# Audio tower: token mixer, rotary attention, ternary and FP4 feed-forward layers

A Trainium2 kernel in raw Bass, and a series of changes to it. Each change is traced through the code, then its result is given.

`audio_tower` runs `token_mixer`, `attention` and `feed_forward` one after another, passing activations through the HBM tensors `h[i]`. In each stage every engine has its own instruction stream; `loop_pairs` unrolls the first and last tiles (groups of four tiles in `feed_forward`) in Python and runs the middle as a runtime loop over tile pairs, with many buffers indexed by the tile's parity `u`. In `token_mixer` each of 32 tiles holds four sequences: the scalar engine computes exponentials `prob` and high parts `phi`, gpsimd and vector subtract to get the low parts `plo`, and the tensor engine accumulates the products in `bankA` and `bankB`. `attention` stages its weights before the loop, splitting `wstage` and `wostage` into a high part (index 0) and a remainder (index 1). Inside a stage, order between engines and DMAs comes from semaphores; in the loops their awaited counts grow with the tile number, while set-up counts such as `w_ready` are fixed.

## The inputs

The reference program's inputs, by name, type and shape:

~~~text
x: float32 [128, 96, 512]
L0_attn_wq: float32 [512, 512]
L0_attn_wk: float32 [128, 512]
L0_attn_wv: float32 [128, 512]
L0_attn_wo: float32 [512, 512]
L0_ffn_w1: float32 [1365, 512]
L0_ffn_w3: float32 [1365, 512]
L0_ffn_w2: float32 [512, 1365]
L1_attn_Wq: float32 [512, 512]
L1_attn_Wk: float32 [512, 128]
L1_attn_Wv: float32 [512, 128]
L1_attn_Wo: float32 [512, 512]
L1_ffn_gate_up_packed: int32 [2816, 64]
L1_ffn_gate_up_scales: float16 [4, 2816]
L1_ffn_down_packed: int32 [512, 176]
L1_ffn_down_scales: float16 [11, 512]
~~~

## The kernel

This version passes the check below. Parts that the changes do not touch are left out, as marked.

~~~python
import numpy as np
import concourse.bass as bass
from concourse import mybir
from contextlib import ExitStack
F32 = mybir.dt.float32
F16 = mybir.dt.float16
BF16 = mybir.dt.bfloat16
I32 = mybir.dt.int32
ALU = mybir.AluOpType
ACT = mybir.ActivationFunctionType
AX = mybir.AxisListType
def loop_pairs(eng, step, first, loop_from, loop_to, last):
    for n in range(first, loop_from):
        step(n // 2, n % 2)
    with eng.Fori(loop_from // 2, loop_to // 2) as k:
        step(k, 0)
        step(k, 1)
    for n in range(loop_to, last):
        step(n // 2, n % 2)
def wait(eng, sem, count):
    if not isinstance(count, int) or count > 0:
        eng.wait_ge(sem, count)
def wait_alone(eng, passed, sem, count):
    if not isinstance(count, int) or count > 0:
        eng.wait_ge(sem, count)
        if not isinstance(count, int):
            eng.sem_inc(passed, 1)
def semaphores(nc, ctx, prefix):
    made = []
    def make(name):
        made.append(nc.alloc_semaphore(prefix + name))
        return made[-1]
# ... lines 33 to 37 left out
def inside(t, tiles):
    return not isinstance(t, int) or 0 <= t < tiles
def token_mixer(nc, x, ident_dram, h_dram, SEQS=128):
    C, T = x.shape[1] // 3, x.shape[2]
    P = 128
    B = P // C
    NT = T // P
    TILES = SEQS // B
    SCALE = float(C) ** -0.5
    PARTS = 3
    KS = PARTS * C
    KM = KS + 2
    W = C + 1
    SLOTS = B * NT
    LEAD, LAG = 8, 12
    with ExitStack() as ctx:
        sb = lambda name, shape, dt: ctx.enter_context(nc.sbuf_tensor(name, shape, dt))
# ... lines 55 to 71 left out
        s1 = ctx.enter_context(nc.psum_tensor("tm_s1", [P, 2, T], F32))
        s2 = ctx.enter_context(nc.psum_tensor("tm_s2", [P, 2, 2, T], F32))
        bankA = ctx.enter_context(nc.psum_tensor("tm_bankA", [P, 512], F32))
        bankB = ctx.enter_context(nc.psum_tensor("tm_bankB", [P, 512], F32))
        sums = [bank[:, 0:2 * NT * W].rearrange("p (b i w) -> p b i w", b=2, i=NT) for bank in (bankA, bankB)]
        vT = bankA[:, :].rearrange("p (j n) -> p j n", j=NT)
        tokT = bankB[:, :].rearrange("p (j n) -> p j n", j=NT)
        ident_in = sem("tm_ident_in")
        ones_set = sem("tm_ones_set")
        qk_in = [sem(f"tm_qk_in{i}") for i in range(2)]
        v_in = [sem(f"tm_v_in{i}") for i in range(2)]
        xhi_done, xlo_done = sem("tm_xhi_done"), sem("tm_xlo_done")
        phi_done = sem("tm_phi_done")
        plo_done, plo_pool = sem("tm_plo_done"), sem("tm_plo_pool")
        vlo_done = sem("tm_vlo_done")
        sp_passed = sem("tm_sp_passed")
        stacked = [[sem(f"tm_stacked{u}{b}") for b in range(B)] for u in range(2)]
        vt_ready = sem("tm_vt_ready")
        v_ready = sem("tm_v_ready")
        s1_ready = sem("tm_s1_ready")
        max_done = sem("tm_max_done")
        mt_ready = sem("tm_mt_ready")
        mhi_done = sem("tm_mhi_done")
        mrow_done = sem("tm_mrow_done")
        mrow_in = sem("tm_mrow_in")
# ... lines 97 to 104 left out
        FIRST, FROM, TO, LAST = -4, 4, (TILES - 3) // 2 * 2, TILES + 2
        VALUES_AT, TOKENS_AT, MAXIMA_AT = 6, 14, 10
        block = ctx.enter_context(nc.Block())
        @block.sync
        def _(sp):
            sp.dma_start(ident[:, :], ident_dram).then_inc(ident_in, 16)
            def load(t, u):
                if inside(t, TILES):
                    wait_alone(sp, sp_passed, xlo_done, t - 1)
                    for part in range(2):
                        sp.dma_start(xqk[u][:, part, :], x[bass.ds(t * B, B)][:, part * C:(part + 1) * C, :])\
                            .then_inc(qk_in[u], 16)
            def load_values(t, u):
                if inside(t, TILES):
                    wait_alone(sp, sp_passed, vt_ready, t - 1)
                    sp.dma_start(xv[u][:, :], x[bass.ds(t * B, B)][:, 2 * C:3 * C, :]).then_inc(v_in[u], 16)
            def store(t, u):
                if inside(t, TILES):
                    wait_alone(sp, sp_passed, htok_ready, t + 1)
                    sp.dma_start(h_dram[bass.ds(t * P, P), :], htok[u][:, :]).then_inc(stored[u], 16)
            def stack(t, u, b):
                if inside(t, TILES):
                    wait_alone(sp, sp_passed, xlo_done, t + 1)
                    wait_alone(sp, sp_passed, s2_ready, 8 * (t - 2) + 2 * b + 2)
                    c = slice(b * C, (b + 1) * C)
                    for g, (lo, hi) in enumerate(((0, 2), (0, 3), (1, 2))):
                        sp.dma_start(qk[u][g * C:(g + 1) * C, :, b, :],
                                     xs[u][c, lo:hi + 1:hi - lo, :]).then_inc(stacked[u][b], 16)
            def maxima(t, u):
                if inside(t, TILES):
                    wait_alone(sp, sp_passed, mrow_done, t + 1)
                    for part in range(2):
                        sp.dma_start(qk[u][KS + part:KS + part + 1, 0, :, :]
                                     .rearrange("o b (i t) -> o (b i) t", i=NT),
                                     mrow[:, part, :]).then_inc(mrow_in, 16)
            def step(k, u):
                n = 2 * k + u
                load(n + 4, u)
                load_values(n + 1, 1 - u)
                store(n - 2, u)
                stack(n + 2, u, 0)
                stack(n + 2, u, 1)
                stack(n + 2, u, 2)
                maxima(n + 1, 1 - u)
                stack(n + 2, u, 3)
            loop_pairs(sp, step, FIRST, FROM, TO, LAST)
            for u in range(2):
                sp.wait_ge(stored[u], 16 * (TILES // 2))
        @block.gpsimd
        def _(pool):
            def x_lo(t, u):
                if inside(t, TILES):
                    wait(pool, xhi_done, t + 1)
                    pool.tensor_tensor(xs[u][:, 1:4:2, :], xqk[u][:, :, :], xs[u][:, 0:4:2, :],
                                       ALU.subtract).then_inc(xlo_done, 1)
            def probs_lo(t, b):
                if inside(t, TILES):
                    for j in range(1, 3):
                        wait(pool, phi_done, 8 * t + 2 * b + j)
                        pool.tensor_tensor(plo[b][:, j, :], prob[b][:, j, :], phi[b][:, j, :],
                                           ALU.subtract).then_inc(plo_pool, 1)
            def step(k, u):
                n = 2 * k + u
                for b in range(B):
                    if b == 1:
                        x_lo(n + 3, 1 - u)
                    probs_lo(n, b)
            loop_pairs(pool, step, FIRST, FROM, TO, LAST)
        @block.scalar
        def _(act):
            def x_hi(t, u, half):
                if inside(t, TILES):
                    wait(act, qk_in[u], 32 * (half + 1))
                    for b in range(B):
                        wait(act, stacked[u][b], 48 * half)
                    nc.scalar.copy(xs[u][:, 0:4:2, :], xqk[u][:, :, :]).then_inc(xhi_done, 1)
            def values_in(t, u):
                if inside(t, TILES):
                    wait(act, vt_ready, t + 1)
                    wait(act, pv_done, 4 * (t - 1))
                    if isinstance(t, int) and t < 2:
                        wait(act, ones_set, 6)
                    nc.scalar.copy(vhi[u][:, 1:NT, :, 0:C], vT[:, 1:NT, :].rearrange("p j (b c) -> p j b c", b=B))\
                        .then_inc(v_ready, 1)
                    nc.scalar.copy(v[u][:, :, 0:C], vT[:, 0, :].rearrange("p (b c) -> p b c", b=B))\
                        .then_inc(v_ready, 1)
            def exps(t, b, h):
                if inside(t, TILES):
                    wait(act, s2_ready, 8 * t + 2 * b + h + 1)
                    if h == 0:
                        wait(act, pv_done, 4 * (t - 1) + b + 1)
                    nc.scalar.activation(prob[b][:, 2 * h:2 * h + 2, :], s2[:, h, :, :], ACT.Exp,
                                         scale=SCALE).then_inc(exp_done, 1)
            def probs_hi(t, b, h):
                if inside(t, TILES):
                    tiles = slice(2, 4) if h else slice(1, 2)
                    wait(act, exp_done, 8 * t + 2 * b + h + 1)
                    nc.scalar.copy(phi[b][:, tiles, :], prob[b][:, tiles, :]).then_inc(phi_done, 1)
            def tokens_out(t, u, half):
                if inside(t, TILES):
                    wait(act, htr_done, t + 1)
                    wait(act, stored[u], 16 * half)
                    nc.scalar.copy(htok[u][:, :], bankB[:, :]).then_inc(htok_ready, 1)
            def step(k, u):
                n = 2 * k + u
                exps(n, 0, 0)
                probs_hi(n - 1, 3, 1)
                exps(n, 0, 1)
                probs_hi(n, 0, 0)
                x_hi(n + 3, 1 - u, k + 1 + u)
                exps(n, 1, 0)
                probs_hi(n, 0, 1)
                values_in(n, u)
                exps(n, 1, 1)
                probs_hi(n, 1, 0)
                exps(n, 2, 0)
                probs_hi(n, 1, 1)
                exps(n, 2, 1)
                probs_hi(n, 2, 0)
                exps(n, 3, 0)
                probs_hi(n, 2, 1)
                exps(n, 3, 1)
                probs_hi(n, 3, 0)
                tokens_out(n - 1, 1 - u, k + (u - 1) // 2)
            loop_pairs(act, step, FIRST, FROM, TO, LAST)
        @block.vector
        def _(dve):
            for u in range(2):
                dve.memset(qk[u][KS:KM, 1, :, :], 1.0).then_inc(ones_set, 1)
                dve.memset(v[u][:, :, C:W], 1.0).then_inc(ones_set, 1)
                dve.memset(vhi[u][:, :, :, C:W], 1.0).then_inc(ones_set, 1)
            def maxes(t, u, m):
                if inside(t, TILES):
                    wait(dve, s1_ready, SLOTS * t + m + 1)
                    if m == 0:
                        wait(dve, mt_ready, t - 1)
                    nc.vector.tensor_reduce(negmax[u][:, m:m + 1], s1[:, m % 2, :], AX.X, ALU.max,
                                            negate=True).then_inc(max_done, 1)
            def probs_lo(t, b):
                if inside(t, TILES):
                    wait(dve, phi_done, 8 * t + 2 * b + 2)
                    nc.vector.tensor_tensor(plo[b][:, 3, :], prob[b][:, 3, :], phi[b][:, 3, :],
                                            ALU.subtract).then_inc(plo_done, 1)
            def values_lo(t, u):
                if inside(t, TILES):
                    wait(dve, v_ready, 2 * t + 2)
                    nc.vector.tensor_tensor(vlo[u][:, 1:NT, :, :], vT[:, 1:NT, :].rearrange("p j (b c) -> p j b c", b=B),
                                            vhi[u][:, 1:NT, :, 0:C], ALU.subtract).then_inc(vlo_done, 1)
            def maxima_parts(t):
                if inside(t, TILES):
                    wait(dve, mt_ready, t + 1)
# ... lines 256 to 258 left out
                    nc.vector.tensor_tensor(mrow[:, 1, :], bankA[0:SLOTS, 0:P], mrow[:, 0, :],
                                            ALU.subtract).then_inc(mrow_done, 1)
            def inverse_sums(t, pair):
                if inside(t, TILES):
# ... lines 263 to 299 left out
        def _(pe):
# ... lines 301 to 323 left out
                        wait(pe, exp_done, 8 * t + 2 * b + j // 2 - 1)
                    last = nc.tensor.matmul(s2[:, j // 2, j % 2, :], qk[u][0:KM, 1, b, j * P:(j + 1) * P],
                                            qk[u][0:KM, 0, b, :], start=True, stop=True)
                    if j % 2 == 1:
                        last.then_inc(s2_ready, 1)
            def sum_values(t, u, q):
                if inside(t, TILES):
                    b, i = divmod(q, NT)
                    if i == 0:
                        wait(pe, plo_pool, 8 * t + 2 * b + 2)
                        wait(pe, plo_done, 4 * t + b + 1)
                        if b == 0:
                            wait(pe, vlo_done, t + 1)
                            wait(pe, mrow_done, min(t + 2, TILES) if isinstance(t, int) else t + 2)
                        elif b == 2:
                            wait(pe, htok_ready, t)
                    out = sums[b // 2][:, b % 2, i, :]
                    rows = slice(i * P, (i + 1) * P)
                    nc.tensor.matmul(out, prob[b][:, 0, rows], v[u][:, b, :], start=True, stop=False)
# ... lines 343 to 349 left out
            def tokens(t, u):
                if inside(t, TILES):
# ... lines 352 to 355 left out
                    last.then_inc(htr_done, 1)
            def maxima(t, u):
                if inside(t, TILES):
                    wait(pe, max_done, SLOTS * (t + 1))
                    wait(pe, vlo_done, t)
                    nc.tensor.transpose(bankA[0:SLOTS, 0:P], negmax[u][:, :], ident[:, :]).then_inc(mt_ready, 1)
            def step(k, u):
                n = 2 * k + u
                for g in range(SLOTS):
                    ahead, m = divmod(g + LEAD, SLOTS)
                    scores_for_max(n + 1 + ahead, (u + 1 + ahead) % 2, k + (u + 1 + ahead) // 2, m)
                    scores(n, u, g)
                    if g < LAG:
                        sum_values(n - 1, 1 - u, SLOTS + g - LAG)
                    else:
                        sum_values(n, u, g - LAG)
                    if g == TOKENS_AT:
                        tokens(n - 1, 1 - u)
                    if g == MAXIMA_AT:
                        maxima(n + 1, 1 - u)
                    if g == VALUES_AT:
                        values_transposed(n, u, k)
            loop_pairs(pe, step, FIRST, FROM, TO, LAST)
def attention(nc, pre, h_dram, out_dram, wqkv_dram, wo_dram, const, HKV, D, rope, TILES=32, prefetch=None):
    P, L, DM = 128, 32, 512
    R = 4
    B = P // L
    KT = DM // P
    G = HKV // 2
    DQ, DKV = R * HKV * D, HKV * D
    DALL = DQ + 2 * DKV
    NB = HKV * B * L
    SB = max(1, NB // 512)
    W = D + 1
    SCALE, EPS = float(D) ** -0.5, 1e-5
    with ExitStack() as ctx:
        sb = lambda name, shape, dt: ctx.enter_context(nc.sbuf_tensor(pre + name, shape, dt))
        sem = semaphores(nc, ctx, pre)
        ps = lambda name, shape, dt: ctx.enter_context(nc.psum_tensor(pre + name, shape, dt))
# ... lines 395 to 436 left out
        S = bankS[:, 0:NB]
        kTp = bankC[:, :].bitcast(F16)[:, 0:4 * P]
        O = bankO[:, :, 0:G * B * W].rearrange("p f (g b w) -> p f g b w", g=G, b=B)
# ... lines 440 to 451 left out
        FIRST, FROM, TO, LAST = -5, 4, (TILES - 5) // 2 * 2, TILES + 2
        block = ctx.enter_context(nc.Block())
        @block.sync
        def _(sp):
            consts = [(ident, "ident"), (ident16, "ident16"), (select, "select"), (bias, pre + "bias"),
                      (own, "own")]
            if rope:
                consts += [(cos, "cos"), (sin, "sin")]
            for dst, name in consts:
                sp.dma_start(dst[:], const[name]).then_inc(c_in, 16)
            sp.dma_start(wstage[:, :].rearrange("p (j n) -> p j n", j=KT),
                         wqkv_dram.rearrange("(j p) n -> p j n", p=P)).then_inc(w_in, 16)
            sp.dma_start(wostage[:, :].rearrange("p (r n) -> p r n", r=R),
                         wo_dram.rearrange("(r p) n -> p r n", p=P)).then_inc(wo_in, 16)
            def load(t, u):
                if inside(t, TILES):
                    wait_alone(sp, s["sp_passed"], s["xn_done"], t - 1)
                    sp.dma_start(hin[u][:, :], h_dram[bass.ds(t * P, P), :]).then_inc(h_in[u], 16)
            def load_residual(t, u):
                if inside(t, TILES):
                    wait_alone(sp, s["sp_passed"], s["out_done"], t - 1)
                    sp.dma_start(hres[u][:, :], h_dram[bass.ds(t * P, P), :]).then_inc(res_in[u], 16)
            def store(t, u):
                if inside(t, TILES):
                    wait_alone(sp, s["sp_passed"], s["out_done"], t + 1)
                    sp.dma_start(out_dram[bass.ds(t * P, P), :], hout[u][:, :]).then_inc(stored[u], 16)
            def step(k, u):
                n = 2 * k + u
                load(n + 5, 1 - u)
                store(n - 2, u)
                load_residual(n, u)
                if prefetch is not None and isinstance(n, int) and 1 <= n < FROM:
                    prefetch(sp, n - 1)
            loop_pairs(sp, step, FIRST, FROM, TO, LAST)
            for u in range(2):
                sp.wait_ge(stored[u], 16 * (TILES // 2))
        @block.gpsimd
        def _(pool):
            pool.wait_ge(c_in, 16 * (7 if rope else 5))
            pool.wait_ge(set_up, 8)
            def inverse_deviation(t, u):
                if inside(t, TILES):
# ... lines 494 to 496 left out
            def cross(t, u, part):
                if inside(t, TILES) and rope:
                    wait_alone(pool, s["pool_passed"], s[("q_copied", "kv_copied")[part]], t + 1)
                    if part == 0:
                        wait_alone(pool, s["pool_passed"], s["rot_done"], t)
                    cols = (slice(0, DQ), slice(DQ, DQ + DKV))[part]
                    n = (DQ, DKV)[part] // 16
# ... lines 504 to 509 left out
            def values(t, u):
                if inside(t, TILES):
                    wait_alone(pool, s["pool_passed"], s["kv_copied"], t + 1)
                    wait_alone(pool, s["pool_passed"], s["o_ready"], t - 1)
                    v = qkv[u][:, DQ + DKV:DALL]
                    spread = lambda a: a.rearrange("p (h d) -> p h d", h=HKV).unsqueeze(2)\
# ... lines 516 to 518 left out
                    pool.tensor_tensor(vhi[u][:, :, :, 0:D], spread(v), mask, ALU.mult).then_inc(s["v_done"], 1)
                    wait_alone(pool, s["pool_passed"], s["v16_done"], t + 1)
                    pool.tensor_tensor(vrest[:, :], v, v16[:, :], ALU.subtract).then_inc(s["vrest_done"], 1)
                    wait_alone(pool, s["pool_passed"], s["vrest_done"], t + 1)
                    pool.tensor_tensor(vlo[u][:, :, :, 0:D], spread(vrest[:, :]), mask, ALU.mult)\
                        .then_inc(s["v_done"], 1)
            def step(k, u):
                n = 2 * k + u
                values(n + 1, 1 - u)
                inverse_deviation(n + 4, u)
                cross(n + 2, u, 0)
                cross(n + 2, u, 1)
            loop_pairs(pool, step, FIRST, FROM, TO, LAST)
        @block.scalar
        def _(act):
            act.wait_ge(w_in, 16)
            nc.scalar.copy(wqkv[0][:, :, :], wstage[:, :].rearrange("p (j n) -> p j n", j=KT)).then_inc(w_hi, 1)
            act.wait_ge(wo_in, 16)
            nc.scalar.copy(wo[0][:, :, :], wostage[:, :].rearrange("p (r n) -> p r n", r=R)).then_inc(w_hi, 1)
            act.wait_ge(set_up, 8)
            def copy_qT(t):
# ... lines 540 to 547 left out
            def copy_kT(t):
                if inside(t, TILES):
# ... lines 550 to 554 left out
                    last.then_inc(s["kT_act"], 1)
            def x_hi(t, u):
                if inside(t, TILES):
                    wait(act, s["xT_ready"], t + 1)
                    wait(act, s["kv_ready"], t - 1)
                    nc.scalar.copy(xhi[u][:, :, :], bankA[:, :].rearrange("p (j n) -> p j n", j=KT))\
                        .then_inc(s["xhi_done"], 1)
            def exps(t):
                if inside(t, TILES):
                    wait(act, s["shift_done"], t + 1)
                    wait(act, s["pT_ready"], t)
                    for f in range(2):
                        half = slice(f * NB // 2, (f + 1) * NB // 2)
                        last = nc.scalar.activation(
                            prob[:, f * G:(f + 1) * G, :, :].rearrange("p g b k -> p b g k"),
                            shifted[:, half].rearrange("p (b g k) -> p b g k", b=B, g=G), ACT.Exp, scale=SCALE)
                    last.then_inc(s["exp_done"], 1)
# ... lines 572 to 577 left out
            def copy_kv(t, u):
                if inside(t, TILES):
                    wait(act, s["kv_ready"], t + 1)
                    nc.scalar.copy(qkv[u][:, DQ:DALL], bankC[:, 0:2 * DKV]).then_inc(s["kv_copied"], 1)
            def probs_hi(t):
                if inside(t, TILES):
                    wait(act, s["pT_ready"], t + 1)
                    wait(act, s["o_ready"], t)
                    nc.scalar.copy(pThi[:, :, :], bankS[:, 0:HKV * P].rearrange("p (h n) -> p h n", h=HKV))\
                        .then_inc(s["pThi_done"], 1)
# ... lines 588 to 607 left out
            def step(k, u):
                n = 2 * k + u
                copy_qT(n + 1)
                copy_kT(n + 1)
                if rope:
                    copy_q(n + 2, u)
                exps(n)
                y_hi(n - 1)
                if not rope:
                    copy_q(n + 2, u)
                copy_kv(n + 2, u)
                probs_hi(n)
                qk_hi(n + 2, u)
                x_hi(n + 3, 1 - u)
            loop_pairs(act, step, FIRST, FROM, TO, LAST)
        @block.vector
        def _(dve):
# ... lines 625 to 628 left out
            for u in range(2):
                nc.vector.tensor_copy(vhi[u][:, :, :, D], own[:, :].unsqueeze(1).broadcast_to([P, HKV, B]))\
                    .then_inc(set_up, 1)
            dve.memset(vlo[0][:, :, :, D], 0.0)
            dve.memset(vlo[1][:, :, :, D], 0.0).then_inc(set_up, 1)
            dve.wait_ge(w_hi, 1)
            nc.vector.tensor_tensor(wqkv[1][:, :, :], wstage[:, :].rearrange("p (j n) -> p j n", j=KT),
                                    wqkv[0][:, :, :], ALU.subtract).then_inc(w_ready, 1)
            dve.wait_ge(w_hi, 2)
            nc.vector.tensor_tensor(wo[1][:, :, :], wostage[:, :].rearrange("p (r n) -> p r n", r=R),
                                    wo[0][:, :, :], ALU.subtract).then_inc(w_ready, 1)
            def row_stats(t, u):
                if inside(t, TILES):
                    nc.vector.bn_stats(stats[u][:, :], hin[u][:, :]).then_inc(s["stats_done"], 1)
            def mean_variance(t, u):
                if inside(t, TILES):
                    wait_alone(dve, s["dve_passed"], s["stats_done"], t + 1)
                    nc.vector.bn_aggr(mv[u][:, :], stats[u][:, :]).then_inc(s["mv_done"], 1)
            def variance_eps(t, u):
# ... lines 648 to 651 left out
            def x_normalised(t, u):
                if inside(t, TILES):
                    wait(dve, s["rstd_done"], t + 1)
                    wait(dve, s["xT_ready"], t - 1)
                    nc.vector.tensor_scalar(xn[u][:, :], hin[u][:, :], mv[u][:, 0:1], rstd[u][:, :],
                                            ALU.subtract, ALU.mult).then_inc(s["xn_done"], 1)
            def copy_kT(t):
                if inside(t, TILES):
# ... lines 660 to 686 left out
            def x_lo(t, u):
                if inside(t, TILES):
                    wait(dve, s["xhi_done"], t + 1)
                    nc.vector.tensor_tensor(xlo[u][:, :, :], bankA[:, :].rearrange("p (j n) -> p j n", j=KT),
                                            xhi[u][:, :, :], ALU.subtract).then_inc(s["xlo_done"], 1)
            def probs_lo(t):
                if inside(t, TILES):
                    wait(dve, s["pThi_done"], t + 1)
                    nc.vector.tensor_tensor(pTlo[:, :, :], bankS[:, 0:HKV * P].rearrange("p (h n) -> p h n", h=HKV),
                                            pThi[:, :, :], ALU.subtract).then_inc(s["pTlo_done"], 1)
            def turn(t, u, part):
                if inside(t, TILES) and rope:
# ... lines 699 to 734 left out
            def qk_lo(t, u):
                if inside(t, TILES):
                    wait(dve, s["qhi_done"], t + 1)
                    src = rot if rope else qkv[u]
                    nc.vector.tensor_tensor(qs[:, :, :, 1, :], src[:, 0:DQ].rearrange("p (h r d) -> p r h d", h=HKV, r=R),
                                            qs[:, :, :, 0, :], ALU.subtract).then_inc(s["qlo_done"], 1)
                    wait(dve, s["khi_done"], t + 1)
                    nc.vector.tensor_tensor(kp[:, 1, :, :, :], src[:, DQ:DQ + DKV].rearrange("p (h d) -> p h d", h=HKV)
                                            .unsqueeze(2).broadcast_to([P, HKV, 2, D]),
                                            kp[:, 0, :, :, :], ALU.subtract).then_inc(s["klo_done"], 1)
            def step(k, u):
                n = 2 * k + u
                residual(n - 2, u, k - 1)
                maxes(n)
                copy_kT(n + 1)
                inverse_sums(n - 1)
                normalise(n - 1)
                shift(n)
                if inside(n + 4, TILES):
                    wait(dve, h_in[u], 16 * (k + 3))
                row_stats(n + 4, u)
                mean_variance(n + 4, u)
                variance_eps(n + 4, u)
                turn(n + 2, u, 0)
                x_normalised(n + 4, u)
                y_lo(n - 1)
                turn(n + 2, u, 1)
                rotate(n + 2)
                probs_lo(n)
                qk_lo(n + 2, u)
                x_lo(n + 3, 1 - u)
            loop_pairs(dve, step, FIRST, FROM, TO, LAST)
        @block.tensor
        def _(pe):
            pe.wait_ge(c_in, 16 * (7 if rope else 5))
            pe.wait_ge(set_up, 8)
            pe.wait_ge(w_ready, 1)
            def transpose_qk(t):
                if inside(t, TILES):
                    wait(pe, s["qlo_done"], t + 1)
                    wait(pe, s["qT_copied"], t)
                    for f in range(2):
                        for r in range(R):
                            at = (f * R + r) * P
                            last = nc.tensor.transpose(bankD[:, at:at + P],
                                                       qs[:, r, f * G:(f + 1) * G, :, :]
                                                       .rearrange("p g a d -> p (g a d)"), ident16[:, :])
                    last.then_inc(s["qT_ready"], 1)
                    wait(pe, s["klo_done"], t + 1)
                    wait(pe, s["kv_copied"], t + 1)
                    for a in range(2):
                        for f in range(2):
                            at = (a * 2 + f) * P
                            last = nc.tensor.transpose(kTp[:, at:at + P],
                                                       kp[:, a, f * G:(f + 1) * G, :, :]
                                                       .rearrange("p g e d -> p (g e d)"), ident16[:, :])
                    last.then_inc(s["kT_ready"], 1)
            def project_out(t):
                if inside(t, TILES):
                    if isinstance(t, int) and t == 0:
                        wait(pe, w_ready, 2)
                    wait(pe, s["yTlo_done"], t + 1)
                    wait(pe, s["q_copied"], t + 4 if not isinstance(t, int) else min(t + 4, TILES))
                    n = 0
                    for r in range(R):
                        hi, lo = (a[:, r, :, :].rearrange("p b q -> p (b q)") for a in (yThi, yTlo))
                        for a, w in ((hi, wo[0]), (hi, wo[1]), (lo, wo[0])):
                            last = nc.tensor.matmul(bankB[:, :], a, w[:, r, :], start=n == 0, stop=n == 3 * R - 1)
                            n += 1
                    last.then_inc(s["z_ready"], 1)
# ... lines 805 to 858 left out
            def transpose_y(t):
                if inside(t, TILES):
                    wait(pe, s["y_done"], t + 1)
                    wait(pe, s["xlo_done"], t + 4 if not isinstance(t, int) else min(t + 4, TILES))
                    for b in range(B):
                        last = nc.tensor.transpose(bankA[:, b * P:(b + 1) * P],
                                                   y[:, b, :, :].rearrange("p h d -> p (h d)"), ident[:, :])
                    last.then_inc(s["yT_ready"], 1)
            def step(k, u):
                n = 2 * k + u
                scores(n)
                transpose_qk(n + 1)
                weigh_values(n - 1, 1 - u)
                project(n + 2, u, bankB[:, 0:DQ], slice(0, DQ), "q_ready", "out_done", n - 1)
                transpose_y(n - 1)
                project(n + 2, u, bankC[:, 0:2 * DKV], slice(DQ, DALL), "kv_ready", "kT_act", n + 2)
                transpose_probs(n)
                transpose_x(n + 3, 1 - u)
                project_out(n - 1)
            loop_pairs(pe, step, FIRST, FROM, TO, LAST)
def load_ternary(sp, src, stage, arrived):
    P = 128
    K, M = src.shape
    full = K // P
    v = stage[:, :].rearrange("p (j n) -> p j n", n=M)
    if K % P:
        sp.dma_start(v[0:K % P, full, :], src[full * P:K, :]).then_inc(arrived, 16)
    sp.dma_start(v[:, 0:full, :], src[0:full * P, :].rearrange("(j p) n -> p j n", p=P)).then_inc(arrived, 16)
def ternary_weights(nc, sources, stage, arrived, targets, scales, counts):
    P = 128
    with ExitStack() as ctx:
        sb = lambda name, shape, dt: ctx.enter_context(nc.sbuf_tensor("tw_" + name, shape, dt))
        sem = semaphores(nc, ctx, "tw_")
        sizes = [t.shape[1] * t.shape[2] for t in targets]
        below = [sb(f"below{i}", [P, sizes[i]], F16) for i in range(3)]
        signs = sb("signs", [P, max(sizes)], F16)
        ones = sb("ones", [P, P], F32)
# ... lines 896 to 898 left out
        total = ctx.enter_context(nc.psum_tensor("tw_total", [P, 512], F32))
        cleared, summed, summed2, totalled, bounded, signed, below_done, below2_done, done = (
            sem(n) for n in "cleared summed summed2 totalled bounded signed below_done below2_done done".split())
        K, M = sources[2].shape
# ... lines 903 to 906 left out
        def _(pe):
            pe.wait_ge(summed, 2)
            pe.wait_ge(summed2, 2)
            pe.wait_ge(cleared, 1)
            nc.tensor.matmul(total[:, 0:3], ones[:, :], rows[:, :], start=True, stop=False)
            nc.tensor.matmul(total[:, 2:3], ones[0:rest, :], last_rows[0:rest, :], start=False, stop=True)\
                .then_inc(totalled, 1)
        @block.scalar
        def _(act):
            for i in range(2):
                act.wait_ge(arrived[i], 16)
                if i:
                    act.wait_ge(summed, 1)
                nc.scalar.activation(signs[:, 0:sizes[i]], stage[i][:, :], ACT.Abs, accum_out=rows[:, i:i + 1])\
                    .then_inc(summed, 1)
            act.wait_ge(bounded, 9)
            for i in range(2):
                if i == 0:
                    act.wait_ge(summed, 2)
                if i:
                    act.wait_ge(below_done, i)
                nc.scalar.activation(signs[:, 0:sizes[i]], stage[i][:, :], ACT.Sign, bias=bounds[:, 0, i:i + 1])\
                    .then_inc(signed, 1)
                act.wait_ge(signed, i + 1)
                nc.scalar.activation(below[i][:, :], signs[:, 0:sizes[i]], ACT.Relu, scale=-1.0)\
                    .then_inc(below_done, 1)
        @block.vector
        def _(dve):
            dve.memset(ones[:, :], 1.0).then_inc(cleared, 1)
            dve.wait_ge(arrived[2], 32)
            nc.vector.tensor_reduce(rows[:, 2:3], stage[2][:, 0:full], AX.X, ALU.add,
                                    apply_absolute_value=True).then_inc(summed2, 1)
# ... lines 939 to 951 left out
            for i in (2, 0, 1):
# ... lines 953 to 956 left out
                for p, c in parts if i == 2 else ((slice(0, P), slice(0, sizes[i])),):
                    nc.vector.scalar_tensor_tensor(flat(targets[i])[p, c], stage[i][p, c], bounds[p, 0, i:i + 1],
                                                   below[i][p, c], ALU.is_gt, ALU.subtract).then_inc(done, 1)
class Fp4Weights:
    def __init__(self, nc, ctx, packed, scales, targets, const):
# ... lines 962 to 966 left out
        sb = lambda name, shape, dt: ctx.enter_context(nc.sbuf_tensor("fw_" + name, shape, dt))
# ... lines 968 to 988 left out
    def load(self, eng, n):
        if 0 <= n < len(self.chunks):
            which, j, c, cols = self.chunks[n]
            _, v = self.views(n)
            if n >= 3:
                eng.wait_ge(self.valued, n - 2)
            eng.dma_start(v(self.words), self.packed[which][j * self.WORDS:(j + 1) * self.WORDS, c:c + cols]
                          .unsqueeze(1).broadcast_to([self.WORDS, 8, cols])).then_inc(self.arrived[n % 3], 16)
            eng.dma_start(v(self.scale), self.scales[which][j:j + 1, c:c + cols].broadcast_to([128, cols]))\
                .then_inc(self.arrived[n % 3], 16)
# ... lines 999 to 1065 left out
def feed_forward(nc, pre, h_dram, out_dram, gate, up, down, scales, const, HID, rms_out, GROUPS=8,
                 beside=None):
    P, DM, GT = 128, 512, 512
    KT, NT = DM // P, GT // P
    MT = (HID + P - 1) // P
    rows = [min(P, HID - m * P) for m in range(MT)]
    EPS, RMS_EPS = 1e-5, 1e-6
    TILES = GROUPS * NT
# ... lines 1074 to 1079 left out
    with ExitStack() as ctx:
        sb = lambda name, shape, dt: ctx.enter_context(nc.sbuf_tensor(pre + name, shape, dt))
# ... lines 1082 to 1092 left out
        gu = [[ctx.enter_context(nc.psum_tensor(f"{pre}gu{i}{w}", [P, GT], F32)) for w in "gu"] for i in range(2)]
        px = ctx.enter_context(nc.psum_tensor(pre + "px", [P, KT * P], F32))
        pz = [ctx.enter_context(nc.psum_tensor(f"{pre}pz{i}", [P, DM], F32)) for i in range(2)]
# ... lines 1096 to 1101 left out
        FIRST, FROM, TO, LAST = -1, 2, (GROUPS - 1) // 2 * 2, GROUPS + 1
# ... lines 1103 to 1112 left out
            def load(g, i):
                if inside(g, GROUPS):
                    t = NT * g + i
                    wait_alone(sp, s["sp_passed"], s["xn_done"], t - 1)
                    sp.dma_start(hin[i % 2][:, :], h_dram[bass.ds(t * P, P), :]).then_inc(h_in[i % 2], 16)
# ... lines 1118 to 1122 left out
            def store(g, i):
                if inside(g, GROUPS):
                    t = NT * g + i
                    wait_alone(sp, s["sp_passed"], s["out_done"], t + 1)
                    sp.dma_start(out_dram[bass.ds(t * P, P), :], hout[i % 2][:, :]).then_inc(stored[i % 2], 16)
# ... lines 1128 to 1156 left out
        def _(pool):
            pool.wait_ge(set_up, 1)
            def inverse_deviation(g, i):
                if inside(g, GROUPS):
                    wait(pool, s["veps_done"], NT * g + i + 1)
                    pool.tensor_tensor(rstd[i % 2][:, :], veps[i % 2][:, :], minus_half[:, :], ALU.pow)\
                        .then_inc(s["rstd_done"], 1)
            def inverse_rms(g, i):
                if inside(g, GROUPS) and rms_out:
                    wait(pool, s["ms_done"], NT * g + i + 1)
                    pool.tensor_tensor(rinv[i % 2][:, :], ms[i % 2][:, :], minus_half[:, :], ALU.pow)\
                        .then_inc(s["rinv_done"], 1)
            def step(k, u):
                n = 2 * k + u
                for m in range(MT):
                    if m in down_at:
                        inverse_rms(n - 1, down_at.index(m))
                    q = slot(n, m)
                    if q is not None:
                        beside.pool_value(pool, q - 1)
                    if m + 3 in norm_at:
                        inverse_deviation(n + 1, norm_at.index(m + 3))
            loop_pairs(pool, step, FIRST, FROM, TO, LAST)
# ... lines 1180 to 1196 left out
            def x_hi(g, i, u):
                if inside(g, GROUPS):
                    wait(act, s["xT_ready"], NT * g + i + 1)
                    if i == 0:
                        wait(act, s["gu_ready"], MT * (g - 1))
                    nc.scalar.copy(xhi[u][:, :, i * P:(i + 1) * P], px[:, :].rearrange("p (j n) -> p j n", j=KT))\
                        .then_inc(s["xhi_done"], 1)
# ... lines 1204 to 1210 left out
            def step(k, u):
                n = 2 * k + u
                for m in range(MT):
                    q = slot(n, m)
                    gate_act(n, m, u)
                    if m:
                        hidden_hi(n, m - 1, u)
                    if q is not None:
                        beside.scalar_high(act, q - 3)
                    if m in down_at:
                        squares(n - 1, down_at.index(m))
                    if m in norm_at:
                        x_hi(n + 1, norm_at.index(m), 1 - u)
                    if q is not None:
                        beside.scalar_prepare(act, q)
                hidden_hi(n, MT - 1, u)
# ... lines 1227 to 1354 left out
            def step(k, u):
                n = 2 * k + u
                for m in range(MT):
                    gate_up(n, m, u)
                    if m in down_at:
                        project(n - 1, down_at.index(m), 1 - u)
                    if m in norm_at:
                        transpose_x(n + 1, norm_at.index(m))
# ... lines 1363 to 1370 left out
def constants():
    P, L, B = 128, 32, 4
# ... lines 1373 to 1392 left out
    out["fp4_biases"] = np.tile(np.array([[-2.0, -6.0]], np.float32), (P, 1))
    inv = (np.float32(1.0) / np.power(np.float32(10000.0), np.arange(0, 16, 2, dtype=np.float32) / np.float32(16))).astype(np.float32)
    angle = np.outer(np.arange(L, dtype=np.float32), inv).astype(np.float32)
    angle = np.tile(angle, (B, 1))
# ... lines 1397 to 1399 left out
_X = "x"
_OUT = (128, 32, 512)
def audio_tower(nc, x, weights, const, out):
    P, TOKENS, DM = 128, 4096, 512
    h = [nc.dram_tensor(f"h{i}", (TOKENS, DM), F32, kind="Internal").ap() for i in range(4)]
    y = out.rearrange("b s d -> (b s) d")
    token_mixer(nc, x, const["ident"], h[0])
    with ExitStack() as outer:
        sources = [weights[n] for n in ("w1", "w3", "w2")]
        tern = [outer.enter_context(nc.sbuf_tensor(f"tern{i}", [P, (w.shape[0] + P - 1) // P, w.shape[1]], F16))
                for i, w in enumerate(sources)]
        scales = outer.enter_context(nc.sbuf_tensor("tern_scales", [P, 3], F32))
        with ExitStack() as ctx:
            stage = [ctx.enter_context(nc.sbuf_tensor(f"tern_stage{i}", [P, t.shape[1] * t.shape[2]], F32))
                     for i, t in enumerate(tern)]
            sem = semaphores(nc, ctx, "tern_")
            arrived = [sem(f"arrived{i}") for i in range(3)]
            attention(nc, "a0_", h[0], h[1], weights["qkv0"], weights["o0"], const, 8, 16, True,
                      prefetch=lambda sp, i: load_ternary(sp, sources[i], stage[i], arrived[i]))
            ternary_weights(nc, sources, stage, arrived, tern, scales, [w.shape[0] * w.shape[1] for w in sources])
        HID = weights["gu"].shape[1] // 2
        gu = [outer.enter_context(nc.sbuf_tensor(f"gu{i}", [P, DM // P, 2 * HID], F16)) for i in range(2)]
        dn = [outer.enter_context(nc.sbuf_tensor(f"dn{i}", [P, HID // P, DM], F16)) for i in range(2)]
        with ExitStack() as ctx:
            fp4 = Fp4Weights(nc, ctx, (weights["gu"], weights["dn"]), (weights["gu_scales"], weights["dn_scales"]),
                             (gu, dn), const)
            feed_forward(nc, "f0_", h[1], h[2], [tern[0]], [tern[1]], [tern[2]], scales, const,
                         sources[0].shape[1], False, beside=fp4)
# ... lines 1428 to 1430 left out
def kernel(**inputs):
# ... lines 1432 to 1434 left out
    def rows_by_repeat(w, heads, d):
        return w.reshape(heads, 4, d, 512).transpose(1, 0, 2, 3).reshape(512, 512)
# ... lines 1437 to 1450 left out
    aps = {k: nc.dram_tensor(k, v.shape, mybir.dt.from_np(v.dtype), kind="ExternalInput").ap()
           for k, v in arrays.items()}
    out = nc.dram_tensor("out", _OUT, F32, kind="ExternalOutput").ap()
# ... lines 1454 to 1457 left out
~~~

## The check

Each version is built for the chip and then run in the instruction-level simulator with its race detector on. The run must end, and the outputs must be finite and agree with the reference within bounds. A version can fail by a data race (a PSUM bank conflict among them), a semaphore race, a deadlock, NaN or inf, wrong values, a read of memory that it has not written, or a refusal by the build. The simulator fills memory that was never written with NaN and refuses most reads of bytes that still belong to an earlier tile.

## Change 1, to the kernel above

~~~diff
--- before.py
+++ after.py
@@ -243,7 +243,7 @@
             def probs_lo(t, b):
                 if inside(t, TILES):
                     wait(dve, phi_done, 8 * t + 2 * b + 2)
-                    nc.vector.tensor_tensor(plo[b][:, 3, :], prob[b][:, 3, :], phi[b][:, 3, :],
+                    nc.vector.tensor_tensor(plo[b][:, 2:4, :], prob[b][:, 2:4, :], phi[b][:, 2:4, :],
                                             ALU.subtract).then_inc(plo_done, 1)
             def values_lo(t, u):
                 if inside(t, TILES):
@@ -330,7 +330,7 @@
                 if inside(t, TILES):
                     b, i = divmod(q, NT)
                     if i == 0:
-                        wait(pe, plo_pool, 8 * t + 2 * b + 2)
+                        wait(pe, plo_pool, 4 * t + b + 1)
                         wait(pe, plo_done, 4 * t + b + 1)
                         if b == 0:
                             wait(pe, vlo_done, t + 1)
~~~

The change has the vector engine's `probs_lo` compute slices 2 and 3 of `plo[b]`, leaves the gpsimd `probs_lo` as it was, and lowers the `plo_pool` count awaited in `sum_values`. Two things are to be checked: whether `plo[b][:, 2, :]` has no two unordered writers, and whether `plo_pool` at `4 * t + b + 1` implies that every gpsimd write to `plo[b]` for tile `t` has finished.

On gpsimd, `for j in range(1, 3):` writes slices 1 and 2 of `plo[b]`; the write of slice 2 waits for `phi_done` at `8 * t + 2 * b + 2`. The vector instruction now writes `plo[b][:, 2:4, :]` after that same count. For `t = 0`, `b = 0` both wait for 2. The gpsimd function awaits neither `plo_done` nor any other vector count, and the vector function does not await `plo_pool`. Slice 2 of `plo[0]` therefore has two writers on two engines with nothing between them, which is a data race.

Gpsimd still increments `plo_pool` twice per `b`, eight times per tile. For `t = 0`, `b = 1` the new count is 2, reached when both writes to `plo[0]` are done and none to `plo[1]`. That is a second fault, and the one that could feed a chip stale bytes, since the two writers of slice 2 store the same difference. It is met later: `sum_values` reads only after `plo_done` counts the vector write, while both writes are released by one `phi_done` count.

Verdict: it fails with a data race.

Result: the version failed with a data race.

~~~text
RaceCondition: Single-core race (core 0)
WRITE(tm_plo0) without proper synchronization with prior op WRITE(tm_plo0) which is DVE instruction #41, but this WRITE is only synchronized with DVE instructions through #36.
Prior Instruction I-1341 : DVE TensorTensor wait:S[tm_phi_done]>=2 out=[dt.float16@tm_plo0_set+1024:[[2048, 128], [1, 1024]]] in=[dt.float32@tm_prob0_set+1024:[[2048, 128], [1, 1024]], dt.float16@tm_phi0_set+1024:[[2048, 128], [1, 1024]]] op=AluOpType.subtract  update:S[tm_plo_done]++1
Current Instruction I-469 :  PL TensorTensor wait:S[tm_phi_done]>=2 out=[dt.float16@tm_plo0_set+1024:[[2048, 128], [1, 512]]] in=[dt.float32@tm_prob0_set+1024:[[2048, 128], [1, 512]], dt.float16@tm_phi0_set+1024:[[2048, 128], [1, 512]]] op=AluOpType.subtract  update:S[tm_plo_pool]++1
~~~

## Change 2, to the kernel above

This one passes the check and is taken as given; a later change starts from it.

~~~diff
--- before.py
+++ after.py
@@ -84,7 +84,7 @@
         phi_done = sem("tm_phi_done")
         plo_done, plo_pool = sem("tm_plo_done"), sem("tm_plo_pool")
         vlo_done = sem("tm_vlo_done")
-        sp_passed = sem("tm_sp_passed")
+        sp_passed, pool_passed = sem("tm_sp_passed"), sem("tm_pool_passed")
         stacked = [[sem(f"tm_stacked{u}{b}") for b in range(B)] for u in range(2)]
         vt_ready = sem("tm_vt_ready")
         v_ready = sem("tm_v_ready")
@@ -144,8 +144,8 @@
                 store(n - 2, u)
                 stack(n + 2, u, 0)
                 stack(n + 2, u, 1)
+                maxima(n + 1, 1 - u)
                 stack(n + 2, u, 2)
-                maxima(n + 1, 1 - u)
                 stack(n + 2, u, 3)
             loop_pairs(sp, step, FIRST, FROM, TO, LAST)
             for u in range(2):
@@ -159,10 +159,9 @@
                                        ALU.subtract).then_inc(xlo_done, 1)
             def probs_lo(t, b):
                 if inside(t, TILES):
-                    for j in range(1, 3):
-                        wait(pool, phi_done, 8 * t + 2 * b + j)
-                        pool.tensor_tensor(plo[b][:, j, :], prob[b][:, j, :], phi[b][:, j, :],
-                                           ALU.subtract).then_inc(plo_pool, 1)
+                    wait(pool, phi_done, 8 * t + 2 * b + 1)
+                    pool.tensor_tensor(plo[b][:, 1, :], prob[b][:, 1, :], phi[b][:, 1, :],
+                                       ALU.subtract).then_inc(plo_pool, 1)
             def step(k, u):
                 n = 2 * k + u
                 for b in range(B):
@@ -207,24 +206,14 @@
                     nc.scalar.copy(htok[u][:, :], bankB[:, :]).then_inc(htok_ready, 1)
             def step(k, u):
                 n = 2 * k + u
-                exps(n, 0, 0)
-                probs_hi(n - 1, 3, 1)
-                exps(n, 0, 1)
-                probs_hi(n, 0, 0)
-                x_hi(n + 3, 1 - u, k + 1 + u)
-                exps(n, 1, 0)
-                probs_hi(n, 0, 1)
-                values_in(n, u)
-                exps(n, 1, 1)
-                probs_hi(n, 1, 0)
-                exps(n, 2, 0)
-                probs_hi(n, 1, 1)
-                exps(n, 2, 1)
-                probs_hi(n, 2, 0)
-                exps(n, 3, 0)
-                probs_hi(n, 2, 1)
-                exps(n, 3, 1)
-                probs_hi(n, 3, 0)
+                for b in range(B):
+                    for h in range(2):
+                        exps(n, b, h)
+                        probs_hi(n, b, h)
+                        if b == 1 and h == 0:
+                            values_in(n, u)
+                    if b == 0:
+                        x_hi(n + 3, 1 - u, k + 1 + u)
                 tokens_out(n - 1, 1 - u, k + (u - 1) // 2)
             loop_pairs(act, step, FIRST, FROM, TO, LAST)
         @block.vector
@@ -243,7 +232,7 @@
             def probs_lo(t, b):
                 if inside(t, TILES):
                     wait(dve, phi_done, 8 * t + 2 * b + 2)
-                    nc.vector.tensor_tensor(plo[b][:, 3, :], prob[b][:, 3, :], phi[b][:, 3, :],
+                    nc.vector.tensor_tensor(plo[b][:, 2:4, :], prob[b][:, 2:4, :], phi[b][:, 2:4, :],
                                             ALU.subtract).then_inc(plo_done, 1)
             def values_lo(t, u):
                 if inside(t, TILES):
@@ -330,7 +319,7 @@
                 if inside(t, TILES):
                     b, i = divmod(q, NT)
                     if i == 0:
-                        wait(pe, plo_pool, 8 * t + 2 * b + 2)
+                        wait(pe, plo_pool, 4 * t + b + 1)
                         wait(pe, plo_done, 4 * t + b + 1)
                         if b == 0:
                             wait(pe, vlo_done, t + 1)
@@ -463,6 +452,8 @@
                          wqkv_dram.rearrange("(j p) n -> p j n", p=P)).then_inc(w_in, 16)
             sp.dma_start(wostage[:, :].rearrange("p (r n) -> p r n", r=R),
                          wo_dram.rearrange("(r p) n -> p r n", p=P)).then_inc(wo_in, 16)
+            if prefetch is not None:
+                prefetch(sp)
             def load(t, u):
                 if inside(t, TILES):
                     wait_alone(sp, s["sp_passed"], s["xn_done"], t - 1)
@@ -480,8 +471,6 @@
                 load(n + 5, 1 - u)
                 store(n - 2, u)
                 load_residual(n, u)
-                if prefetch is not None and isinstance(n, int) and 1 <= n < FROM:
-                    prefetch(sp, n - 1)
             loop_pairs(sp, step, FIRST, FROM, TO, LAST)
             for u in range(2):
                 sp.wait_ge(stored[u], 16 * (TILES // 2))
@@ -791,8 +780,6 @@
                     last.then_inc(s["kT_ready"], 1)
             def project_out(t):
                 if inside(t, TILES):
-                    if isinstance(t, int) and t == 0:
-                        wait(pe, w_ready, 2)
                     wait(pe, s["yTlo_done"], t + 1)
                     wait(pe, s["q_copied"], t + 4 if not isinstance(t, int) else min(t + 4, TILES))
                     n = 0
@@ -876,14 +863,15 @@
                 transpose_x(n + 3, 1 - u)
                 project_out(n - 1)
             loop_pairs(pe, step, FIRST, FROM, TO, LAST)
-def load_ternary(sp, src, stage, arrived):
+def load_ternary(sp, sources, stage, arrived):
     P = 128
-    K, M = src.shape
-    full = K // P
-    v = stage[:, :].rearrange("p (j n) -> p j n", n=M)
-    if K % P:
-        sp.dma_start(v[0:K % P, full, :], src[full * P:K, :]).then_inc(arrived, 16)
-    sp.dma_start(v[:, 0:full, :], src[0:full * P, :].rearrange("(j p) n -> p j n", p=P)).then_inc(arrived, 16)
+    for i, src in enumerate(sources):
+        K, M = src.shape
+        full = K // P
+        v = stage[i][:, :].rearrange("p (j n) -> p j n", n=M)
+        if K % P:
+            sp.dma_start(v[0:K % P, full, :], src[full * P:K, :]).then_inc(arrived[i], 16)
+        sp.dma_start(v[:, 0:full, :], src[0:full * P, :].rearrange("(j p) n -> p j n", p=P)).then_inc(arrived[i], 16)
 def ternary_weights(nc, sources, stage, arrived, targets, scales, counts):
     P = 128
     with ExitStack() as ctx:
@@ -1415,7 +1403,7 @@
             sem = semaphores(nc, ctx, "tern_")
             arrived = [sem(f"arrived{i}") for i in range(3)]
             attention(nc, "a0_", h[0], h[1], weights["qkv0"], weights["o0"], const, 8, 16, True,
-                      prefetch=lambda sp, i: load_ternary(sp, sources[i], stage[i], arrived[i]))
+                      prefetch=lambda sp: load_ternary(sp, sources, stage, arrived))
             ternary_weights(nc, sources, stage, arrived, tern, scales, [w.shape[0] * w.shape[1] for w in sources])
         HID = weights["gu"].shape[1] // 2
         gu = [outer.enter_context(nc.sbuf_tensor(f"gu{i}", [P, DM // P, 2 * HID], F16)) for i in range(2)]
~~~

## Change 3, on top of change 2

~~~diff
--- before.py
+++ after.py
@@ -624,7 +624,7 @@
             nc.vector.tensor_tensor(wqkv[1][:, :, :], wstage[:, :].rearrange("p (j n) -> p j n", j=KT),
                                     wqkv[0][:, :, :], ALU.subtract).then_inc(w_ready, 1)
             dve.wait_ge(w_hi, 2)
-            nc.vector.tensor_tensor(wo[1][:, :, :], wostage[:, :].rearrange("p (r n) -> p r n", r=R),
+            nc.vector.tensor_tensor(wo[1][:, :, :], wstage[:, 0:R * DM].rearrange("p (r n) -> p r n", r=R),
                                     wo[0][:, :, :], ALU.subtract).then_inc(w_ready, 1)
             def row_stats(t, u):
                 if inside(t, TILES):
@@ -757,7 +757,7 @@
         def _(pe):
             pe.wait_ge(c_in, 16 * (7 if rope else 5))
             pe.wait_ge(set_up, 8)
-            pe.wait_ge(w_ready, 1)
+            pe.wait_ge(w_ready, 2)
             def transpose_qk(t):
                 if inside(t, TILES):
                     wait(pe, s["qlo_done"], t + 1)
@@ -780,6 +780,8 @@
                     last.then_inc(s["kT_ready"], 1)
             def project_out(t):
                 if inside(t, TILES):
+                    if isinstance(t, int) and t == 0:
+                        wait(pe, w_ready, 2)
                     wait(pe, s["yTlo_done"], t + 1)
                     wait(pe, s["q_copied"], t + 4 if not isinstance(t, int) else min(t + 4, TILES))
                     n = 0
~~~

The change computes `wo[1]` from the first `R * DM` columns of `wstage` instead of from `wostage`, and makes the tensor engine wait for `w_ready` at 2 both at its start and in `project_out`. Two things are to be checked: whether the buffer from which `wo[0]` is subtracted holds the values of `wo_dram`, and whether `w_ready` reaches 2 without tensor-engine progress.

`wostage` is filled from `wo_dram` and scalar copies it into `wo[0]`. `wstage` is filled from `wqkv_dram`. The vector engine now writes `wo[1]` as `wstage[:, 0:R * DM]` minus `wo[0]`. With `HKV` 8 and `D` 16, `DALL` is 512 + 256 = 768, so `wstage` has 4 * 768 = 3072 columns, and 2048 of them form a legal, written, finite slice. The vector engine has also waited for `w_hi`, which follows `w_in`, so the read is ordered.

`project_out` sums `(hi, wo[0])`, `(hi, wo[1])` and `(lo, wo[0])`. The first two add up to `hi` times `wo[0] + wo[1]`, and that sum is now the slice of the query, key and value weights; `wo[0]` cancels. Instead of a small remainder, `wo[1]` carries a whole different matrix, so the output projection uses the wrong weights.

`w_ready` still gets its two increments from the vector engine before its loop, with no printed wait ahead of them other than on DMA and scalar counts. Both tensor-engine waits for 2 are met, and the run ends with wrong values.

Verdict: it gives wrong values.

Result: the version gave wrong values.

~~~text
output 0 (128, 32, 512): relative error 1.410e+00 (under 2e-2 is asked for); farthest at (70, 1, 370): -4.194817066192627 for 4.959688186645508
~~~

## Change 4, to the kernel above

~~~diff
--- before.py
+++ after.py
@@ -84,7 +84,7 @@
         phi_done = sem("tm_phi_done")
         plo_done, plo_pool = sem("tm_plo_done"), sem("tm_plo_pool")
         vlo_done = sem("tm_vlo_done")
-        sp_passed = sem("tm_sp_passed")
+        sp_passed, pool_passed = sem("tm_sp_passed"), sem("tm_pool_passed")
         stacked = [[sem(f"tm_stacked{u}{b}") for b in range(B)] for u in range(2)]
         vt_ready = sem("tm_vt_ready")
         v_ready = sem("tm_v_ready")
@@ -144,8 +144,8 @@
                 store(n - 2, u)
                 stack(n + 2, u, 0)
                 stack(n + 2, u, 1)
+                maxima(n + 1, 1 - u)
                 stack(n + 2, u, 2)
-                maxima(n + 1, 1 - u)
                 stack(n + 2, u, 3)
             loop_pairs(sp, step, FIRST, FROM, TO, LAST)
             for u in range(2):
~~~

The change allocates a semaphore `pool_passed` in `token_mixer` and moves `maxima(n + 1, 1 - u)` on the sync queue ahead of `stack(n + 2, u, 2)`. Two things are to be checked: whether `mrow_done` can reach the count awaited in `maxima` before `stack(n + 2, u, 2)` is issued, and whether the rows of `qk[1 - u]` that `maxima` writes have no outstanding readers then.

`maxima(n + 1, 1 - u)` on sync waits for `mrow_done` at `n + 2`. That needs the vector engine's `maxima_parts` after the tensor engine's transpose at `g == MAXIMA_AT`, 10. By then `divmod(g + LEAD, SLOTS)` has reached slots 0 to 2 of tile `n + 2`; the `(b i)` order of the maxima rows puts those in sequence 0, whose `stack` is still issued first. Sequence 2 begins at slot 8, which is `g = 0` of the next step. Moreover `stack(n + 2, u, 2)` itself waits for `s2_ready` at `8 * n + 6`, given at `g = 11`, behind the transpose. `sum_values` at `g = 12` of the same step already waits for `mrow_done` at `n + 2`, so the vector engine must deliver that count before the tensor engine needs sequence 2, and no circle forms.

The DMA writes rows 96 and 97 of plane 0 of `qk[1 - u]`; `stack` writes rows 0 to 95. The buffer's previous tile is `n - 1`, whose `scores` matmuls ran in the previous tensor step, ahead of this transpose. The Trainium skill's page "TensorE: Matmul & The Clock Gate" states that matmuls complete in program order, and a transpose is one, so those reads are over when `mrow_done` arrives. `pool_passed` is allocated and used by no printed line.

Verdict: it passes the check.

Result: the version passed the check.
